# Reordering of the prologue: context-weight, GRU-weight and value preparation jobs, their PSUM banks, and the PE, ACT and DVE sequences that serve them

A Trainium2 kernel in raw Bass, reviewed for correctness before it was run.

## The reference

~~~python
import numpy as np
import jax
import jax.numpy as jnp
def _softmax(x, axis=-1):
    return jax.nn.softmax(x, axis=axis)
def _gelu(x):
    return jax.nn.gelu(x, approximate=True)
def _silu(x):
    return jax.nn.silu(x)
def _sigmoid(x):
    return jax.nn.sigmoid(x)
def _layernorm(x, axis=-1, eps=1e-05):
    m = jnp.mean(x, axis=axis, keepdims=True)
    v = jnp.var(x, axis=axis, keepdims=True)
    return (x - m) / jnp.sqrt(v + eps)
def _scatter_add(tgt, idx, src, axis=0):
    return tgt.at[idx].add(src)
def _segment_sum(src, seg, n):
    return jax.ops.segment_sum(src, seg, n)
kernel_name = 'mk_flamingo_gated_d1_seqx_r8_bda07d'
def setup_inputs(seed: int=0):
    np.random.seed(seed)
    _w = jnp.asarray
    def _rec_inputs():
        import jax
        import jax.numpy as jnp
        _rk = jax.random.key(seed)
        x = -9.806e-05 + 1 * jax.random.normal(jax.random.fold_in(_rk, 1), (16, 128, 128), jnp.float32)
        _lenS = 128 - jax.random.randint(jax.random.fold_in(_rk, 7), (16,), 0, max(1, 128 // 4) + 1, jnp.int32)
        _lenS2 = 77 - jax.random.randint(jax.random.fold_in(_rk, 8), (16,), 0, max(1, 77 // 4) + 1, jnp.int32)
        _ctx_1024P = jax.random.normal(jax.random.fold_in(_rk, 11), (16, 16, 128), jnp.float32)
        _ctx_1024c = jax.random.dirichlet(jax.random.fold_in(_rk, 511), 0.3 * jnp.ones((16,), jnp.float32), (16, 77))
        _ctx_1024t = jnp.einsum('bsk,bkd->bsd', _ctx_1024c, _ctx_1024P)
        _ctx_1024t = _ctx_1024t * jax.lax.rsqrt(jnp.mean(jnp.square(_ctx_1024t)) + 1e-12) * 0.953939
        ctx_1024 = -1.52775e-05 + 0.999936 * (_ctx_1024t + 0.3 * jax.random.normal(jax.random.fold_in(_rk, 611), (16, 77, 128), jnp.float32))
        _g = jax.random.normal(jax.random.fold_in(_rk, 9001), (2, 1), jnp.float32)
        _g = jnp.sign(_g) * jnp.maximum(jnp.abs(_g), 1.0) + (_g == 0) * 1.0
        g_xattn = _g[0]
        g_ffn = _g[1]
        return (x, ctx_1024, g_xattn, g_ffn)
    x, ctx_1024, g_xattn, g_ffn = _rec_inputs()
    def _L0_xattn_setup():
        import jax, jax.numpy as jnp
        import numpy as np
        D = 128
        NUM_ITERS = 3
        EPS = 1e-06
        SCALE = D ** (-0.5)
        def rmsnorm(x, w, eps=EPS):
            return x * jax.lax.rsqrt(jnp.mean(x * x, axis=-1, keepdims=True) + eps) * w
        def gru_cell(x, h, wih, whh, bih, bhh):
            gx = x @ wih.T + bih
            gh = h @ whh.T + bhh
            xr, xz, xn = jnp.split(gx, 3, axis=-1)
            hr, hz, hn = jnp.split(gh, 3, axis=-1)
            r = jax.nn.sigmoid(xr + hr)
            z = jax.nn.sigmoid(xz + hz)
            n = jnp.tanh(xn + r * hn)
            return (1.0 - z) * n + z * h
        key = jax.random.key(seed)
        ks = jax.random.split(key, 8)
        B, K, M, d = (8, 64, 512, D)
        w_std = d ** (-0.5)
        return {'slots': jax.random.normal(ks[0], (B, K, d), jnp.float32), 'P': jax.random.normal(ks[1], (B, M, d), jnp.float32), 'Wq': jax.random.normal(ks[2], (d, d), jnp.float32) * w_std, 'Wk': jax.random.normal(ks[3], (d, d), jnp.float32) * w_std, 'Wv': jax.random.normal(ks[4], (d, d), jnp.float32) * w_std, 'gru_wih': jax.random.normal(ks[5], (3 * d, d), jnp.float32) * w_std, 'gru_whh': jax.random.normal(ks[6], (3 * d, d), jnp.float32) * w_std, 'gru_bih': jnp.zeros((3 * d,), jnp.float32), 'gru_bhh': jnp.zeros((3 * d,), jnp.float32), 'slot_norm_w': jnp.ones((d,), jnp.float32), 'input_norm_w': jnp.ones((d,), jnp.float32)}
    _L0_xattn_all = _L0_xattn_setup()
    _L0_xattn_in = {k: v for k, v in _L0_xattn_all.items() if k in ('Wq', 'Wk', 'Wv', 'gru_wih', 'gru_whh', 'gru_bih', 'gru_bhh', 'slot_norm_w', 'input_norm_w')}
    del _L0_xattn_all
    def _L0_ffn_setup():
        import math
        import jax, jax.numpy as jnp
        import numpy as np
        B, T, H = (4, 256, 128)
        E, K, F = (8, 2, 256)
        CAP_FACTOR = 1.25
        def _moe_forward(x, Wg, W_in, W_out):
            b, t, h = x.shape
            xf = x.reshape(-1, h)
            S = xf.shape[0]
            C = int(math.ceil(K * S / E * CAP_FACTOR))
            logits = xf @ Wg
            probs = jax.nn.softmax(logits, axis=-1)
            top_vals, top_idx = jax.lax.top_k(probs, K)
            flat_idx = top_idx.T.reshape(-1)
            onehot = jax.nn.one_hot(flat_idx, E, dtype=jnp.int32)
            cum = jnp.cumsum(onehot, axis=0) - 1
            loc = jnp.take_along_axis(cum, flat_idx[:, None], axis=1)[:, 0]
            loc = loc.reshape(K, S).T
            keep = loc < C
            gates = top_vals * keep.astype(top_vals.dtype)
            denom = jnp.maximum(gates.sum(-1, keepdims=True), 1e-09)
            gates = gates / denom
            loc_c = jnp.where(keep, loc, C)
            e_flat = top_idx.reshape(-1)
            l_flat = loc_c.reshape(-1)
            xk = jnp.broadcast_to(xf[:, None, :], (S, K, h)).reshape(-1, h)
            xk = jnp.where(keep.reshape(-1, 1), xk, 0.0)
            buf = jnp.zeros((E, C + 1, h), x.dtype).at[e_flat, l_flat].set(xk)
            inp = buf[:, :C]
            hid = jnp.einsum('ech,ehf->ecf', inp, W_in)
            a, g = jnp.split(hid, 2, axis=-1)
            hid = jax.nn.gelu(a, approximate=False) * g
            out_e = jnp.einsum('ecf,efh->ech', hid, W_out)
            out_pad = jnp.concatenate([out_e, jnp.zeros((E, 1, h), out_e.dtype)], axis=1)
            gathered = out_pad[e_flat, l_flat].reshape(S, K, h)
            y = (gathered * gates[..., None]).sum(axis=1)
            return y.reshape(b, t, h)
        key = jax.random.key(seed)
        k1, k2, k3, k4 = jax.random.split(key, 4)
        x = jax.random.normal(k1, (B, T, H), dtype=jnp.float32)
        Wg = jax.random.normal(k2, (H, E), dtype=jnp.float32) * 0.02
        W_in = jax.random.normal(k3, (E, H, 2 * F), dtype=jnp.float32) * (1.0 / math.sqrt(H))
        W_out = jax.random.normal(k4, (E, F, H), dtype=jnp.float32) * (1.0 / math.sqrt(F))
        return {'x': x, 'Wg': Wg, 'W_in': W_in, 'W_out': W_out}
    _L0_ffn_all = _L0_ffn_setup()
    _L0_ffn_in = {k: v for k, v in _L0_ffn_all.items() if k in ('Wg', 'W_in', 'W_out')}
    del _L0_ffn_all
    return {'x': x, 'ctx_1024': ctx_1024, 'g_xattn': g_xattn, 'g_ffn': g_ffn, 'L0_xattn_Wq': _L0_xattn_in['Wq'], 'L0_xattn_Wk': _L0_xattn_in['Wk'], 'L0_xattn_Wv': _L0_xattn_in['Wv'], 'L0_xattn_gru_wih': _L0_xattn_in['gru_wih'], 'L0_xattn_gru_whh': _L0_xattn_in['gru_whh'], 'L0_xattn_gru_bih': _L0_xattn_in['gru_bih'], 'L0_xattn_gru_bhh': _L0_xattn_in['gru_bhh'], 'L0_xattn_slot_norm_w': _L0_xattn_in['slot_norm_w'], 'L0_xattn_input_norm_w': _L0_xattn_in['input_norm_w'], 'L0_ffn_Wg': _L0_ffn_in['Wg'], 'L0_ffn_W_in': _L0_ffn_in['W_in'], 'L0_ffn_W_out': _L0_ffn_in['W_out']}
def reference(x, ctx_1024, g_xattn, g_ffn, L0_xattn_Wq, L0_xattn_Wk, L0_xattn_Wv, L0_xattn_gru_wih, L0_xattn_gru_whh, L0_xattn_gru_bih, L0_xattn_gru_bhh, L0_xattn_slot_norm_w, L0_xattn_input_norm_w, L0_ffn_Wg, L0_ffn_W_in, L0_ffn_W_out):
    import jax
    import jax.numpy as jnp
    def _L0_xattn_ref(slots, P, Wq, Wk, Wv, gru_wih, gru_whh, gru_bih, gru_bhh, slot_norm_w, input_norm_w):
        import jax, jax.numpy as jnp
        import numpy as np
        D = 128
        NUM_ITERS = 3
        EPS = 1e-06
        SCALE = D ** (-0.5)
        def rmsnorm(x, w, eps=EPS):
            return x * jax.lax.rsqrt(jnp.mean(x * x, axis=-1, keepdims=True) + eps) * w
        def gru_cell(x, h, wih, whh, bih, bhh):
            gx = x @ wih.T + bih
            gh = h @ whh.T + bhh
            xr, xz, xn = jnp.split(gx, 3, axis=-1)
            hr, hz, hn = jnp.split(gh, 3, axis=-1)
            r = jax.nn.sigmoid(xr + hr)
            z = jax.nn.sigmoid(xz + hz)
            n = jnp.tanh(xn + r * hn)
            return (1.0 - z) * n + z * h
        Pn = rmsnorm(P, input_norm_w)
        k_proj = Pn @ Wk.T
        v_proj = Pn @ Wv.T
        for _ in range(NUM_ITERS):
            sn = rmsnorm(slots, slot_norm_w)
            q_proj = sn @ Wq.T
            scores = jnp.einsum('bkd,bmd->bkm', q_proj, k_proj) * SCALE
            attn = jax.nn.softmax(scores, axis=-2)
            attn = attn / (jnp.sum(attn, axis=-1, keepdims=True) + EPS)
            updates = jnp.einsum('bkm,bmd->bkd', attn, v_proj)
            slots = gru_cell(updates, slots, gru_wih, gru_whh, gru_bih, gru_bhh)
        return slots
    def _L0_ffn_ref(x, Wg, W_in, W_out):
        import math
        import jax, jax.numpy as jnp
        import numpy as np
        B, T, H = (4, 256, 128)
        E, K, F = (8, 2, 256)
        CAP_FACTOR = 1.25
        def _moe_forward(x, Wg, W_in, W_out):
            b, t, h = x.shape
            xf = x.reshape(-1, h)
            S = xf.shape[0]
            C = int(math.ceil(K * S / E * CAP_FACTOR))
            logits = xf @ Wg
            probs = jax.nn.softmax(logits, axis=-1)
            top_vals, top_idx = jax.lax.top_k(probs, K)
            flat_idx = top_idx.T.reshape(-1)
            onehot = jax.nn.one_hot(flat_idx, E, dtype=jnp.int32)
            cum = jnp.cumsum(onehot, axis=0) - 1
            loc = jnp.take_along_axis(cum, flat_idx[:, None], axis=1)[:, 0]
            loc = loc.reshape(K, S).T
            keep = loc < C
            gates = top_vals * keep.astype(top_vals.dtype)
            denom = jnp.maximum(gates.sum(-1, keepdims=True), 1e-09)
            gates = gates / denom
            loc_c = jnp.where(keep, loc, C)
            e_flat = top_idx.reshape(-1)
            l_flat = loc_c.reshape(-1)
            xk = jnp.broadcast_to(xf[:, None, :], (S, K, h)).reshape(-1, h)
            xk = jnp.where(keep.reshape(-1, 1), xk, 0.0)
            buf = jnp.zeros((E, C + 1, h), x.dtype).at[e_flat, l_flat].set(xk)
            inp = buf[:, :C]
            hid = jnp.einsum('ech,ehf->ecf', inp, W_in)
            a, g = jnp.split(hid, 2, axis=-1)
            hid = jax.nn.gelu(a, approximate=False) * g
            out_e = jnp.einsum('ecf,efh->ech', hid, W_out)
            out_pad = jnp.concatenate([out_e, jnp.zeros((E, 1, h), out_e.dtype)], axis=1)
            gathered = out_pad[e_flat, l_flat].reshape(S, K, h)
            y = (gathered * gates[..., None]).sum(axis=1)
            return y.reshape(b, t, h)
        return _moe_forward(x, Wg, W_in, W_out)
    x = x + jnp.tanh(g_xattn[0]) * _L0_xattn_ref(_layernorm(x, axis=-1), ctx_1024, L0_xattn_Wq, L0_xattn_Wk, L0_xattn_Wv, L0_xattn_gru_wih, L0_xattn_gru_whh, L0_xattn_gru_bih, L0_xattn_gru_bhh, L0_xattn_slot_norm_w, L0_xattn_input_norm_w)
    x = x + jnp.tanh(g_ffn[0]) * _L0_ffn_ref(_layernorm(x, axis=-1), L0_ffn_Wg, L0_ffn_W_in, L0_ffn_W_out)
    return x
_drawn_inputs = setup_inputs
def setup_inputs(seed=0):
    import zlib
    import numpy as np
    out = dict(_drawn_inputs(seed))
    spreads = {'L0_xattn_gru_bih': (0.0, 0.1),
     'L0_xattn_gru_bhh': (0.0, 0.1),
     'L0_xattn_slot_norm_w': (1.0, 0.2),
     'L0_xattn_input_norm_w': (1.0, 0.2)}
    factors = {}
    for name, (base, spread) in spreads.items():
        noise = np.random.default_rng([zlib.crc32(name.encode()), seed]).standard_normal(out[name].shape)
        drawn = base * np.exp(spread * noise) if base else spread * noise
        out[name] = jnp.asarray(drawn.astype(out[name].dtype))
    for name, factor in factors.items():
        out[name] = (out[name] * factor).astype(out[name].dtype)
    return out
~~~

## The kernel before

This version passed the check below.

Parts that the change does not touch are left out, as marked.

~~~python
from contextlib import ExitStack
import concourse.bass as bass
from concourse import mybir
F32 = mybir.dt.float32
F32R = mybir.dt.float32r
BF16 = mybir.dt.bfloat16
I32 = mybir.dt.int32
ALU = mybir.AluOpType
ACT = mybir.ActivationFunctionType
AX = mybir.AxisListType
P = 128
D = 128
K = 128
NUM_ITERS = 3
LN_EPS = 1e-5
RMS_EPS = 1e-6
ATTN_EPS = 1e-6
SCALE = D ** -0.5
GB = 4
GN = GB * K
TOPK = 2
def flamingo_block(nc, x, ctx_in, g_xattn, g_ffn, Wq, Wk, Wv, wih, whh, bih, bhh, slot_w, input_w, Wg, W_in, W_out,
                   out):
    B, _, _ = x.shape
    M = ctx_in.shape[1]
    E = Wg.shape[1]
    F = W_out.shape[1]
    G = B // GB
    NS = G * NUM_ITERS
    CAP = -(-TOPK * B * K * 5 // (4 * E))
    CH = CAP // P
    WIN = 2 * CAP
    PAY = 8
    ROW = D + PAY
    TOK1, PR, RK, EX1 = D, D + 1, D + 3, D + 5
    T = B * K
    FC = F // P
    NA = 3
    HALF = [(0, NA), (NA, CH)]
    NCT = [6, 5, 5]
    CT0 = [0, 6, 11]
    FAR = 1.0e5
    assert CAP % P == 0 and K == P and D == P and sum(NCT) == B
    with ExitStack() as st:
        def sb(name, shape, dt=F32):
            return st.enter_context(nc.sbuf_tensor(name, shape, dt))
        def sem(name):
            return st.enter_context(nc.semaphore(name))
        shares = nc.dram_tensor("shares", [TOPK * T, D], F32, kind="Internal").ap()
        late = nc.dram_tensor("late", [T, D], F32, kind="Internal").ap()
        windows = nc.dram_tensor("windows", [E * WIN, ROW], F32, kind="Internal").ap()
# ... lines 52 to 81 left out
        ctxT = sb("ctxT", [P, B, M])
        score_w = sb("score_w", [P, B, M + E])
        v_one = sb("v_one", [M, B, D + 1])
        csq = sb("csq", [M, B, D])
# ... lines 86 to 133 left out
        ex = sb("ex", [P, GB, E])
        pz = sb("pz", [P, GB])
        pinv = sb("pinv", [P, GB])
        nmr = sb("nmr", [P, B])
        prod = sb("prod", [P, GB, TOPK, E])
        brow = sb("brow", [P, GB, TOPK])
        far = sb("far", [P, GB, TOPK])
        dest_f = sb("dest_f", [P, GB, TOPK])
        dest = sb("dest", [P, B, TOPK], I32)
        cnt = sb("cnt", [P, E])
        start_f = sb("start_f", [P, E])
        start = sb("start", [P, E], I32)
        win = sb("win", [P, 2, CH, ROW])
        winT_hi, winT_lo = sb("winT_hi", [P, 2, CAP], F32R), sb("winT_lo", [P, 2, CAP], F32R)
        w_in_hi, w_in_lo = sb("w_in_hi", [P, 2, 2 * F], F32R), sb("w_in_lo", [P, 2, 2 * F], F32R)
        act_a = sb("act_a", [P, 2, NA * P])
        hid = sb("hid", [P, 2, FC, CAP])
        y = sb("y", [P, 2, CH, D])
        m_eq = sb("m_eq", [P, CH, E])
        m_t = sb("m_t", [P, CH])
        m_i = sb("m_i", [P, CH])
        m_d = sb("m_d", [P, CH])
        m_p = sb("m_p", [P, CH, TOPK])
        m_n = sb("m_n", [P, CH])
        m_a = sb("m_a", [P, CH])
        m_b = sb("m_b", [P, CH])
        m_g = sb("m_g", [P, 2, CH])
        m_z = sb("m_z", [P, CH])
        idx = sb("idx", [P, 2, CH], I32)
        bank = [st.enter_context(nc.psum_tensor(f"bank{i}", [P, 512], F32)) for i in range(8)]
        score_ps, turn_ps = bank[0], bank[1]
        hr_ps, hz_ps, hn_ps, xn_ps = bank[4:8]
        def rank_ps(g):
            return bank[3 if g else 0][:, 0:GB * TOPK * E]
        def state_of(g):
            return slotsT[:, g * GB:(g + 1) * GB, :].rearrange("p b k -> p (b k)")
        def upd_ps(j):
            return bank[2 + j // 2][:, (j % 2) * 256:(j % 2) * 256 + D + 1]
        names = ("ld_rows ld_wqk ld_wv ld_whh ld_wih ld_wg ld_g consts ident_ok pre_mm pre_act pre_dve cols_ok "
                 "csq_ok csum_ok cms_ok rstdc_ok st0_ok mv0_ok ve0_ok rs0_ok sq0_ok sqe_ok rstd_ready slots0_ok "
                 "hcols_ok biases_ok tg_ok vones_ok "
                 "upd_done upd_out updT_done updT_out state_turned stats_sum sms_ready scores_done scores_out "
                 "scoresT_done nmaxraw_ok nmax_ready exp_done zinv_ok probs_ready asum_ok ainv_ok hn_done hn_out "
                 "r_gate z_gate n_gate r_done z_done rhn_ok narg_ready cand_ready diff_ok gdiff_ok state_ready "
                 "x1_ready st1_ok mv1_ok ve1_ok rs1_ok rows_ready lg_done logit_ok centre_ok wgc_ok std0_ok xw_ok nmr_ok ft earg_ok ex_ok "
                 "oh_ok before_ok rank_out rank_done dest_ok cnt_done start_ok zeroed prefilled scattered "
                 "win_read0 win_read1 winT_done winT_ok unit_done gelu_done hid_done outA_done outB_done "
                 "moe idx_ok gate_ok y_ready shared0 shared1 late_sent sum_ok out_ready stored ld_win0 ld_win1 ld_wout0 ld_wout1 gate_step w_hi_ok upd_lo_ok hi_ok split_ok w_in_hi_ok w_in_ok winT_hi_ok").split()
        S = {n: sem(n) for n in names}
        ld_late = [sem(f"ld_late{g}") for g in range(G)]
        ld_share = [sem(f"ld_share{g}") for g in range(G)]
        ld_ctx = [sem(f"ld_ctx{c}") for c in range(3)]
        ld_x = [sem(f"ld_x{g}") for g in range(G)]
        block = st.enter_context(nc.Block())
        jobs = [("ctxT", 0, 1, "act"), ("params", 0, 0, "dve"), ("slots0T", 0, 4, "act"), ("score_w", 0, 5, "dve"),
                ("ctxT", 1, 2, "act"), ("ctxT", 2, 3, "act"), ("router", 0, 6, "dve"), ("v", 0, 7, "dve"),
                ("slots0T", 1, 4, "act"), ("whhT", 0, 5, "dve"), ("wihT", 0, 6, "dve"), ("v", 1, 2, "dve"),
                ("score_w", 1, 3, "dve"), ("slots0T", 2, 4, "act"), ("v", 2, 7, "dve"), ("score_w", 2, 5, "dve"),
                ("v", 3, 6, "dve"), ("slots0T", 3, 4, "act")]
        FIRST = 7
        SECOND = 13
        def taken(i):
            return S["pre_" + jobs[i][3]], sum(j[3] == jobs[i][3] for j in jobs[:i + 1])
        def job(what, part):
            return [j[:2] for j in jobs].index((what, part))
        UNITS = 2 * FC
        LINKS = 9
        def later(e, first=2):
            return not isinstance(e, int) or e >= first
        def load_shares(eng, g):
            for k, dst in enumerate((slots0, x_tok)):
                r0 = k * T + g * GN
                eng.dma_start(dst[:, g * GB:(g + 1) * GB, :], shares[r0:r0 + GN, :].rearrange("(b p) d -> p b d", p=P))\
                    .then_inc(ld_share[g], 16)
        def load_late(eng, g):
            eng.dma_start(late_in[:, g * GB:(g + 1) * GB, :], late[g * GN:(g + 1) * GN, :]
                          .rearrange("(b p) d -> p b d", p=P)).then_inc(ld_late[g], 16)
        def store_out(eng, g):
            eng.wait_ge(S["out_ready"], g + 1)
            eng.dma_start(out[g * GB:(g + 1) * GB].rearrange("b p d -> p b d"),
                          x1[:, g * GB:(g + 1) * GB, :]).then_inc(S["stored"], 16)
        @block.sync
        def _(sp):
            def load_ctx(c):
                c0, n = CT0[c], NCT[c]
                sp.dma_start(ctx_tok[:, c0:c0 + n, :], ctx_in[c0:c0 + n].rearrange("b m d -> m b d"))\
                    .then_inc(ld_ctx[c], 16)
            load_ctx(0)
            sp.dma_start(wk_sb[:], Wk).then_inc(S["ld_wqk"], 16)
            sp.dma_start(wq_sb[:], Wq).then_inc(S["ld_wqk"], 16)
            for i, v in enumerate((slot_w, input_w)):
                sp.dma_start(prow[6 + i:7 + i, :], v.rearrange("(a p) -> a p", a=1)).then_inc(S["ld_rows"], 16)
            sp.dma_start(wv_sb[:], Wv).then_inc(S["ld_wv"], 16)
            sp.dma_start(wg_sb[:], Wg).then_inc(S["ld_wg"], 16)
            load_ctx(1)
            load_ctx(2)
            sp.dma_start(whh_sb[:], whh.rearrange("(c p) d -> p c d", p=P)).then_inc(S["ld_whh"], 16)
            sp.dma_start(wih_sb[:], wih.rearrange("(c p) d -> p c d", p=P)).then_inc(S["ld_wih"], 16)
            for i, v in enumerate((g_xattn, g_ffn)):
                sp.dma_start(gts[:, i:i + 1], v.rearrange("(a b) -> a b", a=1).to_broadcast([P, 1]))\
                    .then_inc(S["ld_g"], 16)
            for e in range(2):
                sp.dma_start(win_w[:, e, :], W_in[e]).then_inc(S[f"ld_win{e}"], 16)
                sp.dma_start(wout_w[:, e], W_out[e].rearrange("(c p) h -> p c h", p=P)).then_inc(S[f"ld_wout{e}"], 16)
            sp.wait_ge(S["consts"], 4)
            for e in range(E):
                dst = windows[e * WIN + CAP:(e + 1) * WIN, :].rearrange("(p c) r -> p (c r)", c=CH)
                sp.dma_start(dst, zeros[:]).then_inc(S["zeroed"], 16)
            for g in range(G):
                for dst in (shares[g * GN:(g + 1) * GN], shares[T + g * GN:T + (g + 1) * GN],
                            late[g * GN:(g + 1) * GN]):
                    sp.dma_start(dst.rearrange("(p c) d -> p (c d)", c=GB), zeros[:, 0:GN])\
                        .then_inc(S["prefilled"], 16)
            sp.wait_ge(S["start_ok"], 1)
# ... lines 248 to 282 left out
        def _(pool):
# ... lines 284 to 323 left out
            def split_first(g):
                pool.wait_ge(*taken(job("slots0T", g)))
                split_state(g, g)
            rstd_x(0)
# ... lines 328 to 386 left out
        def _(act):
# ... lines 388 to 397 left out
            def context_squares(g):
# ... lines 399 to 402 left out
                last.then_inc(S["csum_ok"], 1)
            def take(i):
                what, part, bk, who = jobs[i]
                act.wait_ge(S["pre_mm"], i + 1)
                if what == "ctxT":
                    b0, n = CT0[part], NCT[part]
                    src, dst = bank[bk][:, 0:n * M], ctxT[:, b0:b0 + n, :].rearrange("p b m -> p (b m)")
                elif what == "slots0T":
                    src = bank[bk][:]
                    dst = slotsT[:, part * GB:(part + 1) * GB, :].rearrange("p b k -> p (b k)")
                else:
                    src, hi = bank[bk][:, 0:3 * D], {"whhT": whh_hi, "wihT": wih_hi}[what]
                    nc.scalar.activation(hi[:].rearrange("p c d -> p (c d)"), src, ACT.Copy)\
                        .then_inc(S["w_hi_ok"], 1)
# ... lines 417 to 419 left out
            for i in (0, 2, 4, 5):
                take(i)
            context_squares(1)
            for i in (8, 9):
                take(i)
            def exps(s, g):
                par = g % 2
                act.wait_ge(S["nmax_ready"], s + 1)
                if not isinstance(s, int) or s >= 2:
                    act.wait_ge(S["upd_done"], s - 1)
                for j in range(GB):
                    b = g * GB + j
                    last = nc.scalar.activation(probs[:, par, j, :], turn_ps[0:M, j * K:(j + 1) * K], ACT.Exp,
                                                bias=nmax[:, j:j + 1], scale=rstd_c[:, b:b + 1],
                                                accum_out=zsum[:, j:j + 1])
                last.then_inc(S["exp_done"], 1)
            def stats(s):
                act.wait_ge(S["state_turned"], s - 1)
                act.wait_ge(S["sms_ready"], s - 2)
                for j in range(GB):
                    last = nc.scalar.activation(sjunk[:, j, :], turn_ps[:, j * D:(j + 1) * D], ACT.Square,
                                                accum_out=ssum[:, j:j + 1])
                last.then_inc(S["stats_sum"], 1)
            def candidate(s):
                act.wait_ge(S["narg_ready"], s + 1)
                if not isinstance(s, int) or s >= 1:
                    act.wait_ge(S["state_ready"], s)
                nc.scalar.activation(cand[:], narg[:], ACT.Tanh, bias=cols[:, 2:3]).then_inc(S["cand_ready"], 1)
            def step(s, g, with_stats=True, with_next=True):
                if with_stats:
                    stats(s)
                if not isinstance(s, int) or s >= 1:
                    candidate(s - 1)
                act.wait_ge(S["updT_done"], s + 1)
                if not isinstance(s, int) or s >= 1:
                    act.wait_ge(S["n_gate"], s)
                nc.scalar.activation(upd_hi[:], bank[2][:], ACT.Copy).then_inc(S["updT_out"], 1)
                if with_next:
                    exps(s + 1, (g + 1) % G)
                act.wait_ge(S["hn_done"], s + 1)
                if not isinstance(s, int) or s >= 1:
                    act.wait_ge(S["rhn_ok"], s)
                nc.scalar.activation(hnb[:], hn_ps[:], ACT.Identity, bias=hcols[:, 5:6], scale=0.5)\
                    .then_inc(S["hn_out"], 1)
                act.wait_ge(S["r_gate"], s + 1)
                nc.scalar.activation(tr[:], hr_ps[:], ACT.Tanh, bias=rzb[:, 0:1], scale=0.5).then_inc(S["r_done"], 1)
                act.wait_ge(S["z_gate"], s + 1)
                if not isinstance(s, int) or s >= 1:
                    act.wait_ge(S["gdiff_ok"], s)
                nc.scalar.activation(tz[:], hz_ps[:], ACT.Tanh, bias=rzb[:, 1:2], scale=0.5).then_inc(S["z_done"], 1)
            def rows(g):
                act.wait_ge(S["nmr_ok"], g + 1)
                for b in range(g * GB, (g + 1) * GB):
                    last = nc.scalar.activation(rows_sb[:, b, 0:D], x1[:, b, :], ACT.Identity,
                                                bias=nmr[:, b:b + 1], scale=rs1[:, b:b + 1])
                last.then_inc(S["rows_ready"], 1)
            def route_exp(g):
                act.wait_ge(S["earg_ok"], g + 1)
                act.wait_ge(S["rs1_ok"], g + 1)
                for j in range(GB):
                    last = nc.scalar.activation(ex[:, j, :], earg[:, j, :], ACT.Exp,
                                                scale=rs1[:, g * GB + j:g * GB + j + 1], accum_out=pz[:, j:j + 1])
                last.then_inc(S["ex_ok"], 1)
            exps(0, 0)
            take(10)
            context_squares(2)
            context_squares(3)
            take(13)
            take(17)
            act.wait_ge(S["biases_ok"], 1)
            act.wait_ge(S["ld_g"], 32)
            act.wait_ge(S["tg_ok"], 1)
            nc.scalar.activation(tg[:], gts[:], ACT.Tanh).then_inc(S["tg_ok"], 1)
            for s in range(2):
                step(s, s, with_stats=False)
            with act.Fori(2, NS - 2, G) as s0:
                for k in range(G):
                    step(s0 + k, (k + 2) % G)
            step(NS - 2, 2, with_stats=False)
            rows(0)
            route_exp(0)
            step(NS - 1, 3, with_stats=False, with_next=False)
            rows(1)
            route_exp(1)
            candidate(NS - 1)
            for g in range(2, G):
                rows(g)
                route_exp(g)
            def rows_hi(e, h):
                act.wait_ge(S["winT_done"], e + 1)
                nc.scalar.activation(winT_hi[:, h, 0:4 * P], bank[4][:], ACT.Copy)
                nc.scalar.activation(winT_hi[:, h, 4 * P:CAP], bank[5][:, 0:CAP - 4 * P], ACT.Copy)\
                    .then_inc(S["winT_hi_ok"], 1)
            def weights_hi(h, dmas):
                act.wait_ge(S[f"ld_win{h}"], dmas)
                nc.scalar.activation(w_in_hi[:, h, :], win_w[:, h, :], ACT.Copy).then_inc(S["w_in_hi_ok"], 1)
            def expert(e0, h, units0, dma0, last=False):
                for u in range(UNITS):
                    half = u // FC
                    n = (HALF[half][1] - HALF[half][0]) * P
                    q = units0 + (h * UNITS + u)
                    act.wait_ge(S["unit_done"], q + 1)
                    if later(q):
                        act.wait_ge(S["hid_done"], q - 1)
                    nc.scalar.activation(act_a[:, u % 2, 0:n], bank[2 * (u % 2)][:, 0:n], ACT.Gelu)\
                        .then_inc(S["gelu_done"], 1)
                    if u == FC - 1 and not last:
                        rows_hi(e0 + (h + 1), 1 - h)
                    if u == FC and not last:
                        weights_hi(1 - h, dma0 + (16 + 16 * h))
                act.wait_ge(S["gate_ok"], e0 + (h + 1))
                for half, (c0, c1) in enumerate(HALF):
                    act.wait_ge(S["outB_done" if half else "outA_done"], e0 + (h + 1))
                    if half == 0 and later(e0):
                        act.wait_ge(S[f"shared{h}"], dma0 * CH)
                    for c in range(c0, c1):
                        last_y = nc.scalar.activation(y[:, h, c, :], bank[6 + half][:, (c - c0) * D:(c - c0 + 1) * D],
                                                      ACT.Copy, scale=m_g[:, h, c:c + 1])
                    last_y.then_inc(S["y_ready"], 1)
            weights_hi(0, 16)
            rows_hi(0, 0)
# ... lines 541 to 555 left out
        def _(pe):
            def prepare(i):
# ... lines 558 to 568 left out
                elif what == "ctxT":
                    pe.wait_ge(S["ident_ok"], 2)
                    pe.wait_ge(ld_ctx[part], 16)
                    for n in range(NCT[part]):
                        last = nc.tensor.transpose(bank[bk][:, n * M:(n + 1) * M], ctx_tok[:, CT0[part] + n, :],
                                                   ident[0:M, 0:M])
                elif what == "slots0T":
                    pe.wait_ge(S["slots0_ok"], part + 1)
                    for j in range(GB):
                        last = nc.tensor.transpose(bank[bk][:, j * K:(j + 1) * K], slots0[:, part * GB + j, :],
                                                   ident[:])
                elif what == "router":
                    pe.wait_ge(S["ld_wg"], 16)
                    pe.wait_ge(S["centre_ok"], 1)
                    last = nc.tensor.matmul(bank[bk][:, 0:E], centre[:], wg_sb[:], start=True, stop=True)
                elif what == "score_w":
                    pe.wait_ge(*taken(job("params", 0)))
                    pe.wait_ge(*taken(job("ctxT", part)))
# ... lines 587 to 597 left out
                else:
                    pe.wait_ge(S["ld_" + what[:3]], 16)
                    w = {"whhT": whh_sb, "wihT": wih_sb}[what]
                    for c in range(3):
                        last = nc.tensor.transpose(bank[bk][:, c * D:(c + 1) * D], w[:, c, :], ident[:])
                last.then_inc(S["pre_mm"], 1)
            def score(s, g):
# ... lines 605 to 608 left out
                for j in range(GB):
                    b = g * GB + j
                    last = nc.tensor.matmul(score_ps[:, j * (M + E):(j + 1) * (M + E)], slotsT[:, b, :], score_w[:, b, :],
                                            start=True, stop=True)
                last.then_inc(S["scores_done"], 1)
# ... lines 614 to 640 left out
                nc.tensor.matmul(out, w_hi, x_lo, start=False, stop=False)
                return nc.tensor.matmul(out, w_lo, x_hi, start=False, stop=stop)
            def of_state(out, c, g, stop):
                hi, lo = (t[:, g * GB:(g + 1) * GB, :].rearrange("p b k -> p (b k)") for t in (state_hi, state_lo))
                return product(out[:], whh_hi[:, c, :], whh_lo[:, c, :], hi, lo, True, stop)
            def of_update(out, c, start):
                return product(out[:], wih_hi[:, c, :], wih_lo[:, c, :], upd_hi[:], upd_lo[:], start, True)
            def gate_hn(s, g):
                pe.wait_ge(S["split_ok"], s + 1)
                if not isinstance(s, int) or s >= 1:
                    pe.wait_ge(S["hn_out"], s)
                of_state(hn_ps, 2, g, True).then_inc(S["hn_done"], 1)
            def gates_h(s, g):
                if not isinstance(s, int) or s >= 1:
                    pe.wait_ge(S["r_done"], s)
                of_state(hr_ps, 0, g, False)
                if not isinstance(s, int) or s >= 1:
                    pe.wait_ge(S["z_done"], s)
                of_state(hz_ps, 1, g, False)
            def gates_x(s):
                pe.wait_ge(S["upd_lo_ok"], s + 1)
                of_update(hr_ps, 0, False).then_inc(S["r_gate"], 1)
                of_update(hz_ps, 1, False).then_inc(S["z_gate"], 1)
                if not isinstance(s, int) or s >= 1:
                    pe.wait_ge(S["narg_ready"], s)
                of_update(xn_ps, 2, True).then_inc(S["n_gate"], 1)
            def logits(g):
                pe.wait_ge(S["state_ready"], NS - G + g + 1)
                pe.wait_ge(S["scores_out"], NS)
                if g:
                    pe.wait_ge(S["logit_ok"], g)
                    pe.wait_ge(S["rank_out"], 1)
                for j in range(GB):
                    last = nc.tensor.matmul(bank[0][:, 384 + j * E:384 + (j + 1) * E], slotsT[:, g * GB + j, :],
                                            score_w[:, 0, M:M + E], start=True, stop=True)
                last.then_inc(S["lg_done"], 1)
            def ranks(g):
                W = TOPK * E
                o = rank_ps(g)
                now = oh[:, g % 2].rearrange("p t k e -> p (t k e)")
                pe.wait_ge(S["before_ok"], g + 1)
                if g:
                    pe.wait_ge(S["rank_out"], g)
                pe.wait_ge(S["oh_ok"], g + 1)
                nc.tensor.matmul(o, ones_b[:], before[:, g, :].unsqueeze(1).to_broadcast([P, GB, W]),
                                 start=True, stop=False)
                for j in range(1, GB):
                    for k in range(j, GB):
                        nc.tensor.matmul(o[:, k * W:(k + 1) * W], ones_b[:], now[:, (j - 1) * W:j * W],
                                         start=False, stop=False, skip_group_check=True)
                nc.tensor.matmul(o, tri[:], now, start=False, stop=True).then_inc(S["rank_done"], 1)
            for i in range(FIRST):
                prepare(i)
            pe.wait_ge(*taken(job("slots0T", 0)))
            pe.wait_ge(*taken(job("router", 0)))
            score(0, 0)
            for i in range(FIRST, FIRST + 3):
                prepare(i)
            turn_scores(0, None)
            for i in range(FIRST + 3, SECOND):
                prepare(i)
            pe.wait_ge(*taken(job("slots0T", 1)))
            pe.wait_ge(*taken(job("score_w", 1)))
            score(1, 1)
            def rest():
                for i in range(SECOND, len(jobs)):
                    prepare(i)
                pe.wait_ge(*taken(len(jobs) - 1))
                pe.wait_ge(*taken(job("v", 3)))
            def step(s, g, stats_before, more=True):
                if not isinstance(s, int) or s >= 2:
                    pe.wait_ge(S["exp_done"], s + 1)
                    turn_state(s - 2, (g - 2) % G)
                update(s, g)
                turn_scores(s + 1, stats_before)
                if isinstance(s, int) and s == 0:
                    rest()
                if more:
                    score(s + 2, (g + 2) % G)
                turn_update(s)
                gate_hn(s, g)
                gates_h(s, g)
                gates_x(s)
            for s in range(2):
                step(s, s, None)
            with pe.Fori(2, NS - 2, G) as s0:
                for k in range(G):
                    step(s0 + k, (k + 2) % G, (S["stats_sum"], s0 + (k - 1)))
            step(NS - 2, 2, (S["x1_ready"], 1), more=False)
            logits(0)
            ranks(0)
            s, g = NS - 1, 3
            pe.wait_ge(S["exp_done"], NS)
            turn_state(s - 2, 1)
            update(s, g)
            gate_hn(s, g)
            turn_update(s)
            logits(1)
            gates_h(s, g)
            ranks(1)
            gates_x(s)
            pe.wait_ge(S["x1_ready"], 2)
            turn_state(NS - 2, 2)
            logits(2)
            ranks(2)
            pe.wait_ge(S["x1_ready"], 3)
            turn_state(NS - 1, 3)
            logits(3)
            ranks(3)
            pe.wait_ge(S["before_ok"], G + 1)
            nc.tensor.matmul(bank[7][:, 0:E], ones_b[:], before[:, G, 0:E], start=True, stop=True)\
                .then_inc(S["cnt_done"], 1)
            def turn_window(e, h, dmas):
                pe.wait_ge(S[f"win_read{h}"], dmas)
                if later(e, 1):
                    pe.wait_ge(S["winT_ok"], e)
# ... lines 757 to 805 left out
        def _(dve):
# ... lines 807 to 810 left out
            nc.vector.memset(v_one[:, :, D:D + 1], 1.0).then_inc(S["vones_ok"], 1)
            def norm_x(g):
                dve.wait_ge(ld_x[g], 16)
                for b in range(g * GB, (g + 1) * GB):
# ... lines 815 to 829 left out
            def apply_x(g):
# ... lines 831 to 836 left out
                nc.vector.tensor_tensor(std0[:, c], ve0[:, c], rs0[:, c], ALU.mult).then_inc(S["std0_ok"], 1)
            def take(i):
                what, part, bk, who = jobs[i]
                dve.wait_ge(S["pre_mm"], i + 1)
                if what in ("whhT", "wihT"):
                    hi, lo = {"whhT": (whh_hi, whh_lo), "wihT": (wih_hi, wih_lo)}[what]
                    dve.wait_ge(S["w_hi_ok"], 1 if what == "whhT" else 2)
                    nc.vector.tensor_tensor(lo[:].rearrange("p c d -> p (c d)"), bank[bk][:, 0:3 * D],
                                            hi[:].rearrange("p c d -> p (c d)"), ALU.subtract)\
                        .then_inc(S["pre_dve"], 1)
                elif what == "router":
                    nc.vector.tensor_copy(score_w[:, :, M:M + E], bank[bk][:, 0:E].unsqueeze(1)
                                          .to_broadcast([P, B, E])).then_inc(S["pre_dve"], 1)
                elif what == "params":
# ... lines 851 to 854 left out
                    nc.vector.tensor_scalar(mT[:], bank[bk][:, 256:384], cols[:, 7:8], SCALE, ALU.mult, ALU.mult)\
                        .then_inc(S["pre_dve"], 1)
                elif what == "score_w":
                    b0, n = CT0[part], NCT[part]
                    nc.vector.tensor_scalar(score_w[:, b0:b0 + n, 0:M],
                                            bank[bk][:, 0:n * M].rearrange("p (b m) -> p b m", m=M), cols[:, 6:7],
                                            None, ALU.mult).then_inc(S["pre_dve"], 1)
# ... lines 862 to 878 left out
            def neg_max(s, g):
# ... lines 880 to 885 left out
                nc.vector.tensor_tensor(nmax[:], nmax_raw[:], rstd_c[:, g * GB:(g + 1) * GB], ALU.mult)\
                    .then_inc(S["nmax_ready"], 1)
            def norm_probs(s, g):
                dve.wait_ge(S["exp_done"], s + 1)
                nc.vector.reciprocal(zinv[:], zsum[:]).then_inc(S["zinv_ok"], 1)
# ... lines 891 to 939 left out
            def step(s, g, x_round=None):
# ... lines 941 to 948 left out
                if not isinstance(s, int) or s >= 2:
                    mean_squares(s)
                norm_probs(s + 1, (g + 1) % G)
                reset_gate(s)
            n_ft = [0]
# ... lines 954 to 980 left out
                q = g % 2
                dve.wait_ge(S["lg_done"], g + 1)
                dve.wait_ge(S["consts"], 8)
                dve.wait_ge(S["xw_ok"], g + 1)
                nc.vector.scalar_tensor_tensor(logit[:], bank[0][:, 384:384 + GB * E]
                                               .rearrange("p (t e) -> p t e", e=E), tg[:, 0:1],
                                               xw[:, 0, g * GB:(g + 1) * GB, :], ALU.mult, ALU.add)\
                    .then_inc(S["logit_ok"], 1)
                dve.wait_ge(S["logit_ok"], g + 1)
                for j in range(GB):
                    last = nc.vector.max(srt[:, j, :], logit[:, j, :])
                link(last)
                for j in range(GB):
                    last = nc.vector.max_index(who[:, j, :], srt[:, j, :], logit[:, j, :])
                link(last)
                nc.vector.tensor_tensor(oh[:, q], eid[:].unsqueeze(1).unsqueeze(1).to_broadcast([P, GB, TOPK, E]),
                                        bc(who[:, :, 0:TOPK], E), ALU.is_equal).then_inc(S["oh_ok"], 1)
                nc.vector.tensor_tensor(earg[:], srt[:], srt[:, :, 0:1].to_broadcast([P, GB, E]), ALU.subtract)\
                    .then_inc(S["earg_ok"], 1)
                nc.vector.tensor_scalar(brow[:], who[:, :, 0:TOPK], float(WIN), CAP - 1.0, ALU.mult, ALU.add)
                dve.wait_ge(S["oh_ok"], g + 1)
                link(nc.vector.tensor_reduce(osum[:], oh[:, q].rearrange("p t k e -> p (k e) t"), AX.X, ALU.add))
                nc.vector.tensor_tensor(before[:, g + 1, :], before[:, g, :], osum[:], ALU.add)\
                    .then_inc(S["before_ok"], 1)
                nc.vector.tensor_copy(rows_sb[:, g * GB:(g + 1) * GB, EX1], who[:, :, 1])
            def route(g):
                c = slice(g * GB, (g + 1) * GB)
                rk = rows_sb[:, c, RK:RK + TOPK]
                dve.wait_ge(S["rank_done"], g + 1)
                nc.vector.tensor_tensor(prod[:], oh[:, g % 2], rank_ps(g)
                                        .rearrange("p (t k e) -> p t k e", k=TOPK, e=E), ALU.mult)\
                    .then_inc(S["rank_out"], 1)
                dve.wait_ge(S["rank_out"], g + 1)
                link(nc.vector.tensor_reduce(rk, prod[:], AX.X, ALU.add))
                nc.vector.tensor_scalar(far[:], rk, float(CAP), FAR, ALU.is_ge, ALU.mult)
                nc.vector.tensor_tensor(dest_f[:, :, 0], brow[:, :, 0], rk[:, :, 0], ALU.subtract)
                link(nc.vector.scalar_tensor_tensor(dest_f[:, :, 1], rk[:, :, 1], 1.0, brow[:, :, 1], ALU.add,
                                                    ALU.add))
                nc.vector.tensor_tensor(dest[:, c, :], dest_f[:], far[:], ALU.add)
            def probabilities(g):
                c = slice(g * GB, (g + 1) * GB)
                dve.wait_ge(S["ex_ok"], g + 1)
                link(nc.vector.reciprocal(pinv[:], pz[:]))
                nc.vector.tensor_tensor(rows_sb[:, c, PR:PR + TOPK], ex[:, :, 0:TOPK], bc(pinv[:], TOPK), ALU.mult)\
                    .then_inc(S["dest_ok"], 1)
            norm_x(0)
            apply_x(0)
            take(1)
            norm_x(1)
            take(3)
            take(6)
            apply_x(1)
            scale_scores(0, 0, x_round=0)
            norm_x(2)
            dve.wait_ge(S["rstdc_ok"], 1)
            neg_max(0, 0)
            norm_x(3)
            dve.wait_ge(S["vones_ok"], 2)
            take(7)
            nc.vector.tensor_scalar(hcols[:], cols[:, 0:6], 0.5, None, ALU.mult).then_inc(S["hcols_ok"], 1)
            take(9)
            apply_x(2)
            norm_probs(0, 0)
            for i in (10, 11, 12):
                take(i)
            dve.wait_ge(S["hcols_ok"], 1)
            nc.vector.tensor_tensor(rzb[:], hcols[:, 0:2], hcols[:, 3:5], ALU.add).then_inc(S["biases_ok"], 1)
            scale_scores(1, 1, x_round=0)
            norm_update(0)
            apply_x(3)
            neg_max(1, 1)
            for i in (14, 15, 16):
                take(i)
            low_update(0)
            norm_probs(1, 1)
            reset_gate(0)
            step(1, 1, x_round=0)
            with dve.Fori(2, NS - 2, G) as s0:
                later_round = dve.snap((s0 - 2) // G)
                for k in range(G):
                    step(s0 + k, (k + 2) % G, x_round=later_round if k == 0 else None)
            s, g = NS - 2, 2
            scale_scores(s + 1, 3)
            cand_arg(s - 1)
            residual(0)
            norm_update(s)
            neg_max(s + 1, 3)
            low_update(s)
            new_state(s - 1, 1)
            norm_probs(s + 1, 3)
            reset_gate(s)
            moments(0)
            choose(0)
            shift(0)
            route(0)
            s, g = NS - 1, 3
            cand_arg(s - 1)
            residual(1)
            norm_update(s)
            moments(1)
            probabilities(0)
            choose(1)
            low_update(s)
            state_diff(s - 1, 2)
            new_state(s - 1, 2)
            reset_gate(s)
            shift(1)
            route(1)
            cand_arg(s)
            residual(2)
            probabilities(1)
            moments(2)
            choose(2)
            state_diff(s, 3)
            new_state(s, 3)
            route(2)
            shift(2)
            residual(3)
            moments(3)
            probabilities(2)
            choose(3)
# ... lines 1102 to 1209 left out
_INS = ["x", "ctx_1024", "g_xattn", "g_ffn", "L0_xattn_Wq", "L0_xattn_Wk", "L0_xattn_Wv", "L0_xattn_gru_wih",
        "L0_xattn_gru_whh", "L0_xattn_gru_bih", "L0_xattn_gru_bhh", "L0_xattn_slot_norm_w",
        "L0_xattn_input_norm_w", "L0_ffn_Wg", "L0_ffn_W_in", "L0_ffn_W_out"]
def kernel(**inputs):
# ... lines 1214 to 1219 left out
    for name in _INS:
        a = _np.ascontiguousarray(inputs[name])
        arrays[f"in_{name}_dram"] = a
        args.append(nc.dram_tensor(f"in_{name}_dram", a.shape, _mybir.dt.from_np(a.dtype), kind="ExternalInput").ap())
    shape = inputs["x"].shape
    args.append(nc.dram_tensor("out_0_dram", shape, _mybir.dt.float32, kind="ExternalOutput").ap())
# ... lines 1226 to 1229 left out
~~~

## The change

The change shortens the path to the second group's scores and the first group's update. `score_w` part 1 is prepared before `wihT` and `v` part 1, so `score(1, 1)` waits on fewer evacuations. `v` part 1 moves to bank 7, which leaves bank 2 free for the first update. On the Vector engine, `norm_x(3)` moves behind `take(7)`, `take(9)` and `take(10)`, `apply_x(2)` gives way to the first softmax normalisation, and `turn_scores(0, None)` is issued one job earlier on the PE.

~~~diff
--- before.py
+++ after.py
@@ -186,10 +186,10 @@
         ld_x = [sem(f"ld_x{g}") for g in range(G)]
         block = st.enter_context(nc.Block())
         jobs = [("ctxT", 0, 1, "act"), ("params", 0, 0, "dve"), ("slots0T", 0, 4, "act"), ("score_w", 0, 5, "dve"),
                 ("ctxT", 1, 2, "act"), ("ctxT", 2, 3, "act"), ("router", 0, 6, "dve"), ("v", 0, 7, "dve"),
-                ("slots0T", 1, 4, "act"), ("whhT", 0, 5, "dve"), ("wihT", 0, 6, "dve"), ("v", 1, 2, "dve"),
-                ("score_w", 1, 3, "dve"), ("slots0T", 2, 4, "act"), ("v", 2, 7, "dve"), ("score_w", 2, 5, "dve"),
+                ("slots0T", 1, 4, "act"), ("whhT", 0, 5, "dve"), ("score_w", 1, 3, "dve"), ("wihT", 0, 6, "dve"),
+                ("v", 1, 7, "dve"), ("slots0T", 2, 4, "act"), ("v", 2, 7, "dve"), ("score_w", 2, 5, "dve"),
                 ("v", 3, 6, "dve"), ("slots0T", 3, 4, "act")]
         FIRST = 7
         SECOND = 13
         def taken(i):
@@ -480,9 +480,9 @@
                     last = nc.scalar.activation(ex[:, j, :], earg[:, j, :], ACT.Exp,
                                                 scale=rs1[:, g * GB + j:g * GB + j + 1], accum_out=pz[:, j:j + 1])
                 last.then_inc(S["ex_ok"], 1)
             exps(0, 0)
-            take(10)
+            take(11)
             context_squares(2)
             context_squares(3)
             take(13)
             take(17)
@@ -693,12 +693,12 @@
                 prepare(i)
             pe.wait_ge(*taken(job("slots0T", 0)))
             pe.wait_ge(*taken(job("router", 0)))
             score(0, 0)
-            for i in range(FIRST, FIRST + 3):
+            for i in range(FIRST, FIRST + 2):
                 prepare(i)
             turn_scores(0, None)
-            for i in range(FIRST + 3, SECOND):
+            for i in range(FIRST + 2, SECOND):
                 prepare(i)
             pe.wait_ge(*taken(job("slots0T", 1)))
             pe.wait_ge(*taken(job("score_w", 1)))
             score(1, 1)
@@ -1033,17 +1033,18 @@
             scale_scores(0, 0, x_round=0)
             norm_x(2)
             dve.wait_ge(S["rstdc_ok"], 1)
             neg_max(0, 0)
-            norm_x(3)
             dve.wait_ge(S["vones_ok"], 2)
             take(7)
             nc.vector.tensor_scalar(hcols[:], cols[:, 0:6], 0.5, None, ALU.mult).then_inc(S["hcols_ok"], 1)
             take(9)
+            take(10)
+            norm_x(3)
+            norm_probs(0, 0)
             apply_x(2)
-            norm_probs(0, 0)
-            for i in (10, 11, 12):
-                take(i)
+            take(11)
+            take(12)
             dve.wait_ge(S["hcols_ok"], 1)
             nc.vector.tensor_tensor(rzb[:], hcols[:, 0:2], hcols[:, 3:5], ALU.add).then_inc(S["biases_ok"], 1)
             scale_scores(1, 1, x_round=0)
             norm_update(0)
~~~

## The check

The check is the build for the chip, then a run in the instruction-level simulator with its race detector on. The run must end, and the outputs must be finite and agree with the reference within bounds. The ways it can end:

A. it passes
B. a data race: two accesses to the same memory (SBUF, PSUM or DRAM) that nothing orders, a PSUM bank conflict among them
C. a semaphore race: a wait that different increments can meet, or an increment or clear that is not ordered with a wait and can change what the wait sees
D. deadlock or hang: instructions wait on each other for ever, whether the build finds the cycle, the simulator stops, or the run times out
E. NaN or inf turns up in an output or on the way
F. wrong values: finite, but they differ from the reference by more than the check allows
G. a read of memory that was never written or still holds another tile's data, or an access out of bounds
H. the build refuses the kernel: no space, an operand or instruction that the hardware rules do not allow, or a check of the builder such as low-precision accumulation
I. the chip stops the program with an error

## The review, before the run

**Job order against each consumer.**
- The new list is 9 `whhT` (bank 5), 10 `score_w` 1 (bank 3), 11 `wihT` (bank 6), 12 `v` 1 (bank 7). Jobs 13 to 17 keep their indices.
- The PE prepares 7, 8, then `turn_scores(0, None)`, then 9 to 12, so `pre_mm` still rises in index order.
- DVE takes 1, 3, 6, 7, 9, 10, 11, 12, 14, 15, 16, which is ascending. The counts that `taken` returns are therefore true: `v` 0 is 4, `whhT` 5, `score_w` 1 is 6, `wihT` 7, `v` 1 is 8, `v` 3 is 11.
- ACT takes 0, 2, 4, 5, 8, 9, 11, 13, 17. The edit from `take(10)` to `take(11)` follows `wihT`, so the DVE wait on `w_hi_ok` for 1 and then 2 still matches.

**The weaker wait before `score(1, 1)`.** `taken(job("score_w", 1))` was `pre_dve` 8 and is now 6, so it no longer covers `wihT` and `v` 1. Each thing it used to cover has another guard:
- `update(0, 0)` writes banks 2 and 3. Bank 2 was last used by `ctxT` 1, and `prepare(10)` waits on `taken(job("ctxT", part))`. Bank 3 was last used by `score_w` 1, which is waited on directly.
- `v` 0 is count 4, still below 6, so `update(0, 0)` has its values.
- `v` 1 is first needed by `update(1, 1)`. `rest()` in step 0 waits for `taken(job("v", 3))`, count 11.
- DVE may write `v_one` batches 4 to 7 while `update(0, 0)` reads 0 to 3. Those slices are disjoint.
- `wih_hi`, `wih_lo` and banks 4 to 7 are used by the gates only after `rest()`.

**Bank 7 used three times (jobs 7, 12, 14).** The wait on a bank's previous user sits in the omitted head of `prepare`. Bank 4 already served jobs 2, 8, 13 and 17, so that wait must select the latest user. Job 12 then waits for `pre_dve` 4, and job 14 for 8. The Trainium skill's PSUM page makes simultaneous PE and Vector access to one bank and quadrant an error, so this wait matters.

**Deadlock trace.**
- ACT `take(9)` now depends on `prepare(9)`, which follows `turn_scores(0)`. That needs `scale_scores(0, 0)`, which sits early on DVE and does not need ACT's `exps`.
- DVE `neg_max(0, 0)` needs the turned scores and `rstdc_ok` 1, which is waited for just before it. `take(7)`, `take(9)` and `take(10)` then need jobs 7, 9 and 10 plus ACT's `take(9)`.
- `prepare(10)` needs ACT takes 4 and 5, both early.
- `norm_probs(0, 0)` needs `exps(0, 0)`, which ACT runs after `take(9)` once `nmax_ready` is 1.
- DVE `take(11)` needs ACT `take(11)`, directly after `exps(0, 0)`. `prepare(12)` needs `take(7)`. No cycle appears.
- In `rest()`, job 13 needs `apply_x(2)` and job 17 needs `apply_x(3)`. DVE reaches `apply_x(3)` after `norm_update(0)`, which needs only `update(0, 0)`, issued before `rest()`.

**DVE reordering.** `norm_x` still runs 0 to 3, and `norm_x(3)` still precedes `apply_x(2)`, so per-group counts hold. `norm_probs(0, 0)` shares no visible buffer with `apply_x(2)` and waits on `exp_done` 1. `hcols_ok` is still waited on before `rzb`.

**Least trusted place.** `norm_x(3)` now follows the `vones_ok` wait for 2 and takes 7, 9 and 10. If the omitted Pool program placed `rstd_x(3)` before a signal those steps need, the two engines would block each other. Nothing visible shows this. `rstdc_ok` 1 is already consumed before the old position of `norm_x(3)`, so Pool cannot place that signal behind `rstd_x(3)`. A memset-type signal would naturally come at the start.

**Safe.** Values and dtypes are unchanged, since the same instructions run in another order. `v` 1 fills 4·128 = 512 columns, one bank. `score_w` 1 fills 5·77 = 385. The steady loop, routing and experts are untouched.

Chances: A 0.86, B 0.05, C 0.01, D 0.05, E 0.005, F 0.01, G 0.01, H 0.004, I 0.001.

Forecast: A

## The result

The version passed the check.

## An earlier try

An earlier version of this change failed with a data race:

~~~text
PsumBankConflict: PSUM bank conflict (core 0): PE WRITE(bank2) and the earlier DVE READ(bank2) both use PSUM bank 2, partitions 0-31, and nothing orders them: the earlier instruction is DVE instruction #83 and engine PE is only synchronized with DVE instructions through #76. Two engines may not access one 2048-byte PSUM bank within the same 32-partition quadrant at the same time, reads included and whether or not their bytes overlap (here partitions 0-76 on DVE and 0-127 on PE): the bank is one single-ported RAM per partition and the hardware does not arbitrate. On trn2 the NEFF runs to completion and NRT reports TRAINIUM_NC_ERROR_TYPE_PSUM_COLLISION (NRT_EXEC_COMPLETED_WITH_ERR, code 1004), a colliding read can return corrupted data and a colliding Activation or DVE write is mostly dropped; measured for every pairing of a PE write, an Activation read or write and a DVE read or write in one block, clean across quadrants and across banks. Order the two with a semaphore wait, or put them on different banks. (neuron-cc's scheduler fences such pairs, in a pass concourse does not run; Tile serializes the accesses to each PSUM bank.)
[cut]
~~~

From that version to this one:

~~~diff
--- before.py
+++ after.py
@@ -182,19 +182,19 @@
         S = {n: sem(n) for n in names}
         ld_late = [sem(f"ld_late{g}") for g in range(G)]
         ld_share = [sem(f"ld_share{g}") for g in range(G)]
         ld_ctx = [sem(f"ld_ctx{c}") for c in range(3)]
         ld_x = [sem(f"ld_x{g}") for g in range(G)]
         block = st.enter_context(nc.Block())
         jobs = [("ctxT", 0, 1, "act"), ("params", 0, 0, "dve"), ("slots0T", 0, 4, "act"), ("score_w", 0, 5, "dve"),
                 ("ctxT", 1, 2, "act"), ("ctxT", 2, 3, "act"), ("router", 0, 6, "dve"), ("v", 0, 7, "dve"),
                 ("slots0T", 1, 4, "act"), ("whhT", 0, 5, "dve"), ("score_w", 1, 3, "dve"), ("wihT", 0, 6, "dve"),
-                ("v", 1, 2, "dve"), ("slots0T", 2, 4, "act"), ("v", 2, 7, "dve"), ("score_w", 2, 5, "dve"),
+                ("v", 1, 7, "dve"), ("slots0T", 2, 4, "act"), ("v", 2, 7, "dve"), ("score_w", 2, 5, "dve"),
                 ("v", 3, 6, "dve"), ("slots0T", 3, 4, "act")]
         FIRST = 7
         SECOND = 13
         def taken(i):
             return S["pre_" + jobs[i][3]], sum(j[3] == jobs[i][3] for j in jobs[:i + 1])
         def job(what, part):
             return [j[:2] for j in jobs].index((what, part))
         UNITS = 2 * FC
         LINKS = 9
~~~

## Which parts matter

Each of these was run through the same check:

- the change without its part at lines 697 to 700 (from `for i in range(FIRST, FIRST + 3):`) of the kernel before: passed the check

## Why

The riskiest place is the wait in front of `score(1, 1)`. The line `pe.wait_ge(*taken(job("score_w", 1)))` computes its own value by counting jobs of the same engine. Moving `score_w` 1 forward therefore lowers the number.

In the old list the DVE jobs were params 1, `score_w` 0 at 2, router 3, `v` 0 at 4, `whhT` 5, `wihT` 6, `v` 1 at 7 and `score_w` 1 at 8. The wait for 8 therefore also covered the evacuation of `v` 1. In the new list `score_w` 1 is 6, `wihT` 7 and `v` 1 is 8. The wait for 6 no longer covers `v` 1.

That lost cover matters because the next PE work after `score(1, 1)` is `update(0, 0)`. Its outputs come from `bank[2 + j // 2]`, so they use banks 2 and 3.

The earlier try differs from this version only in `("v", 1, 2, "dve")`. There DVE's read of bank 2 in `take(12)` comes after count 6 and, in DVE's code order, after `norm_probs(0, 0)`, so the wait for 6 does not cover it. The tool reported a PE write to bank 2 against an earlier DVE read of it. The read covered partitions 0-76, which fits `v` with M = 77. The write covered partitions 0-127, which fits the K = 128 rows of an update. The message names no source line, but `rest()` comes before the first `turn_update`, so `update(0, 0)` is the first candidate.

Moving `v` 1 to bank 7 removes the pair. What remains is ordered:

- **Bank 2.** Its last user is `ctxT` 1, evacuated by ACT as `pre_act` 3. The wait for `taken(job("slots0T", 1))` is `pre_act` 5 and covers it before `update(0, 0)`.
- **Bank 3.** Its last user is `score_w` 1, and the wait for `pre_dve` 6 is exactly its evacuation.
- **Bank 7.** It serves `v` 0, `v` 1 and `v` 2, then `xn_ps`. The first `gates_x` comes after `rest()`, whose last wait is `taken(job("v", 3))`, value 11, above 8 and 9. Between the jobs, the order rests on the part of `prepare` that is left out. The race detector accepted it.
- **Values for `update(0, 0)`.** `v` 0 is count 4, below 6. `v` 1 is first needed by `update(1, 1)`, which follows `rest()`.

The job numbers stay consistent. DVE takes 9, 10, 11, 12 in order, so the `pre_dve` counts mean what `taken` says. ACT's `take(10)` became `take(11)`, which is still `wihT`. Had it stayed at 10, ACT would have looked up `score_w` in the dictionary of `whhT` and `wihT`, a build failure. That variant was not run.

No cycle forms on the prologue. In code order DVE runs `neg_max(0, 0)`, then `take(7)`, `take(9)`, `take(10)`, `norm_x(3)` and `norm_probs(0, 0)`. ACT runs `take(9)`, then `exps(0, 0)`, then `take(11)`. DVE's `take(9)` needs ACT's first, `norm_probs(0, 0)` needs `exps(0, 0)`, and DVE's `take(11)` needs ACT's last. These waits point forward in both programs, and the run ended.

The earlier place of `turn_scores(0, None)` does not decide the outcome. The change without its part at lines 697 to 700 also passed.

The evidence does not settle whether the new order is faster, and it gives no run for the DVE reordering alone.

## On a chip

The skill's PSUM page says the chip does not arbitrate two engines on one bank and quadrant, so the chip too needs such accesses ordered. No chip run is shown, and nothing shown tells whether the reordering saves time there.

## The review in hindsight

The forecast was right. The deciding step was the section on the weaker wait: "was `pre_dve` 8 and is now 6, so it no longer covers `wihT` and `v` 1." It then went through what the old value had covered and found another guard for each, including bank 2, "last used by `ctxT` 1". That is the bank on which the earlier try, with `v` 1 still in bank 2, raced.

For bank 2 the review cited only the wait inside `prepare(10)`. The direct wait for `slots0T` 1, at `pre_act` 5, covers the same evacuation.

Its "least trusted place" was the later `norm_x(3)`, not bank 2. The bank argument had already been closed by counts, but the run with a failure points to the bank.

## What to carry to other kernels

When a job list is reordered and its waits are computed from list position, recompute every wait value and list what the larger old value covered by accident. Each of those buffers or PSUM banks needs another wait before its next reader or writer, or must move, and then the users of its new place need the same check. The evacuation of a PSUM bank and a matmul into the same bank and quadrant must be ordered, even if the two touch different bytes.
